# Transformer block: windowed attention, local convolution, layer norms and routed experts

A Trainium2 kernel in raw Bass, and a series of changes to it. Each change is traced through the code, then its result is given.

Every engine runs the same slot loop from `pipeline`: an unrolled head, a `Fori` over turns of `PERIOD` slots, and an unrolled tail. In slot `n` a stage handles the item that lies `LAG` slots back; a unit is eight windows, a strip has `UNITS` = 3 units, and a tile has two strips. TensorE forms projections, scores and value products in PSUM; ScalarE evacuates, exponentiates and places the bias; VectorE transposes and combines; GpSimd and the sync engine issue DMAs. Most SBUF buffers are rings of two slots chosen by `r % 2`. Order between engines comes from semaphores: a consumer waits for a count derived from its strip, unit or tile number, and a reuse of a slot in a two-slot ring comes after the reader two items back.

## The inputs

The reference program's inputs, by name, type and shape:

~~~text
x: float32 [8, 64, 96, 96]
L0_conv_qkv_w: float32 [96, 32]
L0_conv_lepe_w: float32 [32, 1, 3, 3]
L0_conv_bias_table: float32 [49, 8]
L0_ffn_router_w: float32 [64, 8]
L0_ffn_router_b: float32 [8]
L0_ffn_expert_w: float32 [8, 64, 64]
L0_ffn_expert_b: float32 [8, 64]
~~~

## The kernel

This version passes the check below. Parts that the changes do not touch are left out, as marked.

~~~python
from contextlib import ExitStack
import numpy as np
import concourse.bass as bass
from concourse import mybir
FP32 = mybir.dt.float32
BF16 = mybir.dt.bfloat16
ALU = mybir.AluOpType
ACT = mybir.ActivationFunctionType
AX = mybir.AxisListType
B, C, H, W = 8, 64, 96, 96
CH = C // 2
HEADS, HD = 8, 4
SP = 4
TOK = SP * SP
E = 8
ROLL = 2
STRIPS = H // SP
SPX = SP * W
WIN = W // SP
UW = 8
UNITS = WIN // UW
PAIRED = WIN // 2
UPAIR = UW // 2
HALFW = W // 2
UPX = UW * TOK
KEYS = 4 * TOK
UK = UW * KEYS
TSLOT = 2 * UNITS
TBLK = SPX // 128
GE = 2 * E
N_UNIT, N_STRIP, N_TILE = B * STRIPS * UNITS, B * STRIPS, B * STRIPS // 2
IMT = STRIPS // 2
LN1_EPS, LN2_EPS = 1e-6, 1e-5
LAG = dict(
    centre=0, variance=1, store_xn=2, load_strips=9, value=11, query_key=12,
    spread_k=13, turn_v=14, place_bias=15, spread_v=17, score=16, shift=17,
    turn_p=19, product=20, divide=23,
    store_z=24, load_halo=29, load_tile=33, conv=34, y_first=37, y_second=38, y_third=38, tile_sum=39, tile_variance=40, router=41, logits=44,
    take_logits=44, gates=45, gap_exp=46, turn_gates=47, pair_yn=47, store_gates=48, spread_gates=49,
    expert_bias=52, products=53, experts=54, tile_out=56)
PERIOD = STRIPS * UNITS
DEPTH = LAG["tile_out"]
HEAD = -(-DEPTH // PERIOD) * PERIOD
PAIRS = E // 2
PRODUCT_AT = {(0, 1): 0, (1, 0): 1, (1, 1): 2, (2, 0): 3}
EXPERT_AT = {(0, 0): 0, (1, 0): 1, (1, 1): 2, (2, 0): 3}
SIDES = (0, -1, 1)
HALO = 2 * SP + 2
BOTH, ROLLED, PLAIN = 0, 1, 2
def conv_rows(t):
    rows = [[(0, 2 * SP, BOTH)], [(0, 2 * SP, BOTH)]]
    if t == 0:
        rows = [[(0, 1, ROLLED), (1, 2, BOTH), (2, 3, PLAIN), (3, 2 * SP, BOTH)],
                [(0, 1, BOTH), (1, 2, PLAIN), (2, 2 * SP, BOTH)]]
    if t == IMT - 1:
        rows[1] = [(0, 2 * SP - 1, BOTH), (2 * SP - 1, 2 * SP, ROLLED)]
    return rows
class Slot:
    def __init__(self, number, turn=None):
        self.n, self.turn = number, turn
    def _item(self, lag, span, total):
        at = self.n - LAG[lag]
        if self.turn is None and not 0 <= at // span < total:
            return None
        k = at // span
        return (k if self.turn is None else self.turn * (PERIOD // span) + k), k
    def unit(self, lag):
        return self._item(lag, 1, N_UNIT)
    def strip(self, lag):
        return self._item(lag, UNITS, N_STRIP) if (self.n - LAG[lag]) % UNITS == 0 else None
    def in_strip(self, lag):
        got = self._item(lag, UNITS, N_STRIP)
        return got and (*got, (self.n - LAG[lag]) % UNITS)
    def tile(self, lag):
        return self._item(lag, TSLOT, N_TILE) if (self.n - LAG[lag]) % TSLOT == 0 else None
    def in_tile(self, lag):
        got = self._item(lag, TSLOT, N_TILE)
        return got and (*got, (self.n - LAG[lag]) % TSLOT)
    def image(self, r, per_image):
        return r // per_image if self.turn is None else self.turn + r // per_image
    def later(self, residue, least):
        assert self.turn is None or residue >= least
        return residue >= least
def strips_to(s, count):
    return min(count, N_STRIP) if s.turn is None else count
def tiles_to(s, count):
    return min(count, N_TILE) if s.turn is None else count
def units_to(s, count):
    return min(count, N_UNIT) if s.turn is None else count
def pipeline(eng, body):
    turns = (N_UNIT - HEAD) // PERIOD - 1
    for n in range(HEAD):
        body(Slot(n))
    with eng.Fori(0, turns) as turn:
        for n in range(HEAD, HEAD + PERIOD):
            body(Slot(n, turn))
    for n in range(HEAD + turns * PERIOD, N_UNIT + DEPTH + 1):
        body(Slot(n))
def _constants():
# ... lines 100 to 102 left out
    same64 = (p[:, None] // C == p[None, :] // C).astype(np.float32)
    parts = {
        "ident": np.eye(128),
        "centre": np.eye(128) - same64 / C,
        "mean": same64 / C,
        "mask_q": ((p[:, None] // 16 & 1) == np.arange(2)[None, :]) * HD ** -0.5,
        "mask_v": (p[:, None] // TOK % 2 == np.arange(2)[None, :]),
        "ones": (g[:, None] == o32 // HD % 4) & (p[:, None] // TOK % 2 == o32 // 16),
        "rank": np.tile(E - np.arange(E), (128, 1)),
        "eps1": np.full((128, 1), LN1_EPS),
        "eps2": np.full((128, 1), LN2_EPS),
    }
    return {name: a.astype(np.float32) for name, a in parts.items()}
def _place(parts):
    at, cols = {}, 0
    for name, a in parts.items():
        at[name] = (cols, a.shape[1])
        cols += a.shape[1]
    return at, cols
CONSTS = _constants()
TABLE_AT, TABLE_COLS = _place({**CONSTS, "wq": CONSTS["ident"], "wk": CONSTS["ident"], "wv": CONSTS["ident"],
# ... lines 124 to 128 left out
def tile_channels():
    return [half * CH + h * HEADS + a * 4 + m for m in range(4) for half in range(2) for h in range(HD) for a in range(2)]
def lay_tile(x):
    parts = x[:, tile_channels()].reshape(B, C, IMT, 2 * SP, 2, HALFW)
    return np.ascontiguousarray(parts.transpose(0, 2, 4, 1, 3, 5)).reshape(B, IMT, 128, SPX)
def unlay(out):
    parts = out.reshape(B, IMT, 2, C, 2 * SP, HALFW).transpose(0, 3, 1, 4, 2, 5).reshape(B, C, H, W)
    return np.ascontiguousarray(parts[:, np.argsort(tile_channels())])
def lay_tables(qkv_w, lepe_w, bias_table, router_w, router_b, expert_w, expert_b):
    t = np.zeros((128, TABLE_COLS), np.float32)
    def put(name, rows, col, value):
        at, n = TABLE_AT[name]
        t[:, at:at + n][rows, col] = value
    for name, a in CONSTS.items():
        put(name, slice(0, 128), slice(0, a.shape[1]), a)
    for g in range(4):
        roll, half = g // 2, g % 2
        rows = slice(g * CH, (g + 1) * CH)
        for place in range(HEADS):
            a, m = place // 4, place % 4
            head = (place - roll * ROLL) % HEADS
            for h in range(HD):
                for part, name in ((0, "wq"), (1, "wk")):
                    put(name, rows, g * CH + a * 16 + h * 4 + m, qkv_w[part * CH + h * HEADS + head])
                own = (h * HEADS + place - roll * ROLL) % CH
                put("wv", rows, g * CH + (m * 2 + a) * HD + h, qkv_w[2 * CH + own])
            for i in range(TOK):
                for y in range(2):
                    for j in range(TOK):
                        dr, dw = i // SP - j // SP + SP - 1, i % SP - j % SP + SP - 1
                        put("bias", g * CH + a * TOK + i, (m * 2 + y) * TOK + j, bias_table[dr * (2 * SP - 1) + dw, head])
    order = tile_channels()
# ... lines 161 to 184 left out
def metaformer_block(nc, x, x_tile, tables, out):
    ctx = ExitStack()
    with ctx:
        def sb(name, shape, dt=FP32):
            return ctx.enter_context(nc.sbuf_tensor(name, shape, dt))
        def sem(name):
            return ctx.enter_context(nc.semaphore(name))
        def sems(name):
            return [sem(name + "0"), sem(name + "1")]
        z = nc.dram_tensor("z", [B, 128, 2, H * HALFW], FP32, kind="Internal").ap()
        xn = nc.dram_tensor("xn", [B, C, H, W], FP32, kind="Internal").ap()
        gate_rows = nc.dram_tensor("gate_rows", [2, GE, SPX], FP32, kind="Internal").ap()
        table = sb("table", [128, TABLE_COLS])
        def const(name, rows=128):
            at, n = TABLE_AT[name]
            return table[0:rows, at:at + n]
# ... lines 201 to 204 left out
        halo = sb("halo", [128, 2, HALO * W])
        conv_w = sb("conv_w", [128, 3, 6, C])
        conv_parts = sb("conv_parts", [128, 2, 6, C])
        sq = sb("sq", [128, 2, SPX])
        rstd = sb("rstd", [128, 2, SPX])
        k_sb = sb("k_sb", [128, 2, SPX])
        v_sb = sb("v_sb", [128, 2, SPX])
        vt = sb("vt", [128, 2, PAIRED, HEADS, HD])
        qx = sb("qx", [128, 2, WIN, 2, TOK])
        kx = sb("kx", [128, 2, 4, SPX])
        vx = sb("vx", [128, 2, PAIRED, HEADS, 32])
        prob = sb("prob", [128, 4, UK])
        probT = sb("probT", [128, 2, PAIRED, 4, 32])
        row_max = sb("row_max", [128, 2, UW * 4])
        row_inv = sb("row_inv", [128, 2, SPX])
        fin = sb("fin", [128, 2, SPX])
        xt = sb("xt", [128, 2, SPX])
# ... lines 222 to 236 left out
        banks = [ctx.enter_context(nc.psum_tensor(f"bank{n}", [128, 512], FP32)) for n in range(8)]
        bank_s, bank_o, bank_d, bank_p, bank_c, bank_f = banks[0:2], banks[2], banks[3], banks[4:6], banks[6], banks[7]
        table_loaded = sem("table_loaded")
        x_loaded, xn_stored, xs_loaded = sems("x_loaded"), sems("xn_stored"), sems("xs_loaded")
        xc_made, xc_saved, sq_made, var_made = sem("xc_made"), sem("xc_saved"), sem("sq_made"), sem("var_made")
        ln_made, rstd_made, xn_made = sem("ln_made"), sem("rstd_made"), sem("xn_made")
        v_made = sem("v_made")
        conv_step, conv_w_made, halo_loaded, conv_made = sem("conv_step"), sem("conv_w_made"), sems("halo_loaded"), sem("conv_made")
        q_made, k_made, q_saved, k_saved = sem("q_made"), sem("k_made"), sem("q_saved"), sem("k_saved")
        v_copied, vt_made = sem("v_copied"), sem("vt_made")
        k_spread, v_spread, spread_cleared = sems("k_spread"), sem("v_spread"), sem("spread_cleared")
        banks_written, bias_made, bias_placed = sem("banks_written"), sem("bias_made"), sem("bias_placed")
        score_made, max_made, shifted = sem("score_made"), sem("max_made"), sem("shifted")
        exp_made, probT_made, pv_made = sem("exp_made"), sem("probT_made"), sem("pv_made")
        log_made, inv_made, fin_made = sem("log_made"), sem("inv_made"), sem("fin_made")
        z_stored, tile_loaded, out_stored = sems("z_stored"), sems("tile_loaded"), sems("out_stored")
        y_step, y_made = sem("y_step"), sem("y_made")
# ... lines 254 to 263 left out
        def wait_alone(eng, signal, count):
            eng.wait_ge(signal, count)
            eng.sem_inc(passed, 1)
        def windows(rows):
            return rows.rearrange("p (i n x) -> p n i x", i=SP, x=SP)
        def by_window(flat):
            return flat.rearrange("p (n i x) -> p n i x", i=SP, x=SP)
        def pair_columns(rows, at):
            return rows.rearrange("p (n m y j) -> p n y m j", m=4, y=2, j=TOK)[:, at // 2, at % 2]
        def out_window(rows, n):
            return rows.rearrange("p (i n x) -> p n i x", i=SP, x=SP)[:, n]
        def by_rows(flat, width):
            return flat.rearrange("p (i x) -> p i x", x=width)
        def tiles_loaded_to(s, r):
            last = r % IMT
            return s.image(r, IMT) * (30 + 2 * (r % 2)) + (last // 2 + 1) * 5 + (2 if last == IMT - 1 else 0)
        def halos_to(s, r):
            last = r % IMT
            return s.image(r, IMT) * 14 + (last // 2 + 1) * 2 + (2 if last >= IMT - 2 else 0)
        def per_row(flat):
            return flat.rearrange("p (r j) -> p r j", j=TOK)
        def over_keys(vec):
            return vec.unsqueeze(2).broadcast_to([128, UW * 4, TOK])
        MM = nc.tensor.matmul
        N_SPREAD_CLEARED = 2
        XS_DMAS, K_DMAS, V_PARTS, GATE_DMAS = 5, 8, 8, 2
        block = ctx.enter_context(nc.Block())
        @block.sync
        def _(sp):
            sp.dma_start(table[:, :], tables).then_inc(table_loaded, 16)
            x_flat = x.rearrange("b c r w -> b c (r w)")
            xn_flat = xn.rearrange("b c r w -> b c (r w)")
            def load_x(r, im):
                for half in range(2):
                    at = (r % IMT * (2 * SP) + half * SP) * W
                    sp.dma_start(xa[half * C:(half + 1) * C, r % 2, :],
                                 x_flat[bass.ds(im, 1)][:, :, at:at + SPX].rearrange("b c n -> c (b n)"))\
                        .then_inc(x_loaded[r % 2], 16)
            load_x(0, 0)
            def slot(s):
# ... lines 304 to 310 left out
                if ti := s.tile("store_xn"):
# ... lines 312 to 318 left out
                if ti := s.tile("load_strips"):
# ... lines 320 to 326 left out
                    im, ring, t = bass.ds(s.image(r, IMT), 1), r % 2, r % IMT
                    def put(rows, at, src_c, row, n):
                        sp.dma_start(xs[rows, 2 * ring:2 * ring + 2, :].rearrange("p a n -> p (a n)")[:, at * W:(at + n) * W],
                                     xn_flat[im][:, src_c, row * W:(row + n) * W]
                                     .rearrange("b c n -> c (b n)")).then_inc(xs_loaded[ring], 16)
# ... lines 332 to 342 left out
                if ti := s.tile("load_halo"):
# ... lines 344 to 347 left out
                    def put_halo(copy, at, row, n):
                        sp.dma_start(halo[copy * C:(copy + 1) * C, r % 2, at * W:(at + n) * W],
                                     xn_flat[im][:, :, row * W:(row + n) * W].rearrange("b c n -> c (b n)"))\
                            .then_inc(halo_loaded[r % 2], 16)
# ... lines 352 to 364 left out
                if ti := s.tile("load_tile"):
# ... lines 366 to 378 left out
                    sp.dma_start(xt[:, r % 2, :], x_tile[im][:, t].rearrange("b p n -> p (b n)"))\
                        .then_inc(tile_loaded[r % 2], 16)
                    def put_z(dst, roll, y, at, row, rows):
                        sp.dma_start(dst[y * C:(y + 1) * C, r % 2, at * HALFW:(at + rows) * HALFW],
                                     z_of[roll, y][:, :, row * HALFW:(row + rows) * HALFW]).then_inc(tile_loaded[r % 2], 16)
                    for y_ in range(2):
                        put_z(z0t, 0, y_, 0, t * (2 * SP), 2 * SP)
# ... lines 386 to 391 left out
                if ti := s.tile("store_gates"):
                    k, r = ti
                    wait_alone(sp, gateT_saved, k + 1)
                    if s.later(r, 2):
                        for p in range(PAIRS):
                            wait_alone(sp, gate_spread[p], (k - 1) * (GATE_DMAS * 16))
                    sp.dma_start(gate_rows[r % 2].rearrange("g (b n) -> b g n", b=TBLK), gateT[:, r % 2, :]).then_inc(gate_stored[r % 2], 16)
                if (ti := s.in_tile("spread_gates")) and ti[2] < PAIRS:
# ... lines 400 to 409 left out
                if ti := s.tile("tile_out"):
# ... lines 411 to 417 left out
            for p in range(2):
                sp.wait_ge(out_stored[p], N_TILE // 2 * 16)
        @block.gpsimd
        def _(pool):
            G = nc.gpsimd
            G.memset(kx[:, :, :, :].rearrange("p a c n -> p (a c n)"), 0.0).then_inc(spread_cleared, 1)
            G.memset(vx[:, :, :, :, :].rearrange("p a n k c -> p (a n k c)"), 0.0).then_inc(spread_cleared, 1)
            pool.wait_ge(spread_cleared, N_SPREAD_CLEARED)
            def slot(s):
                if st := s.strip("spread_k"):
                    k, r = st
                    wait_alone(pool, k_saved, k + 1)
                    if s.later(r, 2):
                        wait_alone(pool, score_made, (k - 1) * UNITS)
                    for m in range(4):
                        for at, to in ((0, C), (C, 0)):
                            pool.dma_start(kx[to + m:to + C:4, r % 2, m, :], k_sb[at + m:at + C:4, r % 2, :])\
                                .then_inc(k_spread[r % 2], 16)
                if ti := s.tile("pair_yn"):
                    k, r = ti
                    wait_alone(pool, yn_made, k + 1)
                    if s.later(r, 2):
                        wait_alone(pool, gx_made, (k - 1) * PAIRS)
                    for half in range(2):
                        for to in range(2):
                            pool.dma_start(yn_pair[to * C:(to + 1) * C, r % 2, half, :],
                                           yn[half * C:(half + 1) * C, r % 2, :]).then_inc(yn_paired[r % 2], 16)
            pipeline(pool, slot)
        @block.tensor
        def _(pe):
            pe.wait_ge(table_loaded, 16)
            pe.wait_ge(conv_w_made, 1)
            for p in range(2):
                MM(bank_s[p][:, :], const("ident"), table[:, 0:UK], start=True, stop=True).then_inc(banks_written, 1)
            def slot(s):
                ex = s.in_tile("experts")
                def expert(place):
                    p = ex and EXPERT_AT.get((ex[2], place))
                    if p is None:
                        return
                    k, r, _ = ex
                    pe.wait_ge(gx_made, k * PAIRS + (p + 1))
                    for half in range(2):
                        last = MM(bank_f[half * C:(half + 1) * C, 0:SPX], const("experts")[:, p * C:(p + 1) * C], gx[:, p % 2, half, :],
                                  start=False, stop=(p == PAIRS - 1), skip_group_check=True)
                    last.then_inc(expert_made, 1)
                if u := s.unit("score"):
                    n, r = u
                    k, kr, j = s.in_strip("score")
                    if j == 0:
                        pe.wait_ge(k_spread[kr % 2], (k // 2 + 1) * (K_DMAS * 16))
                        pe.wait_ge(q_saved, (k + 1) * 2)
                    wait_alone(pe, bias_placed, n + 1)
                    for w in range(UW):
                        win = j * UPAIR + w // 2 + w % 2 * PAIRED
                        for g in range(4):
                            at = slice(g * CH, g * CH + CH)
                            last = MM(pair_columns(bank_s[r % 2][at, :], w),
                                      qx[at, kr % 2, win, :, :].rearrange("p a i -> p (a i)"),
                                      kx[at, kr % 2, :, win * TOK:(win + 1) * TOK],
                                      start=False, stop=(w == UW - 1), skip_group_check=True)
                    last.then_inc(score_made, 1)
                if ti := s.tile("turn_gates"):
                    k, r = ti
# ... lines 482 to 485 left out
                if ti := s.tile("variance"):
                    k, r = ti
                    pe.wait_ge(sq_made, k + 1)
                    if s.later(r, 2):
                        pe.wait_ge(k_saved, 2 * k - 3)
                    MM(bank_p[1][:, 0:SPX], const("mean"), sq[:, r % 2, :], start=True, stop=True).then_inc(var_made, 1)
                if st := s.strip("value"):
                    k, r = st
                    pe.wait_ge(xs_loaded[r // 2 % 2], (k // 4 + 1) * (XS_DMAS * 16))
                    if r % 2:
                        pe.wait_ge(sq_made, tiles_to(s, (k - 1) // 2 + 3))
                    if ti := s.tile("router"):
                        pe.wait_ge(fln_made, ti[0] + 1)
                    MM(bank_p[0][:, 0:SPX], wv, xs[:, r % 4, :], start=True, stop=True).then_inc(v_made, 1)
                if st := s.strip("query_key"):
                    k, r = st
                    if (s.n - LAG["router"] - 1) % TSLOT == 0 and (ti := Slot(s.n - 1, s.turn).tile("router")):
                        pe.wait_ge(logitT_saved, ti[0] + 1)
                    if (s.n - LAG["logits"] - 1) % TSLOT == 0 and (ti := Slot(s.n - 1, s.turn).tile("logits")):
                        pe.wait_ge(logit_saved, ti[0] + 1)
                    if r % 2:
                        pe.wait_ge(ln_made, tiles_to(s, (k - 1) // 2 + 3))
                    wait_alone(pe, v_copied, k + 1)
                    for g in range(4):
                        at, to = slice(g * CH, g * CH + CH), slice((g + 2) % 4 * CH, (g + 2) % 4 * CH + CH)
                        q_last = MM(bank_p[0][at, 0:SPX], wq[at, at], xs[at, r % 4, :], start=True, stop=True)
                        k_last = MM(bank_p[1][to, 0:SPX], wk[at, at], xs[at, r % 4, :], start=True, stop=True)
                    q_last.then_inc(q_made, 1)
                    k_last.then_inc(k_made, 1)
                expert(1)
                if ti := s.tile("logits"):
# ... lines 517 to 519 left out
                    for blk in range(TBLK):
                        last = nc.tensor.transpose(bank_p[1][:, blk * GE:(blk + 1) * GE],
                                                   logitT[:, blk * 128:(blk + 1) * 128], const("ident", GE)[:, 0:GE])
                    last.then_inc(logit_made, 1)
                if (ti := s.in_tile("conv")) and ti[2] < len(SIDES):
                    k, r, side = ti
# ... lines 526 to 541 left out
                    if side == 2:
                        last.then_inc(conv_made, 1)
                if u := s.unit("product"):
                    n, r = u
                    k, kr, j = s.in_strip("product")
                    pe.wait_ge(probT_made, n + 1)
                    if j == 0:
                        pe.wait_ge(v_spread, (k + 1) * V_PARTS)
                        if s.later(kr, 1):
                            pe.wait_ge(fin_made, k)
                            pe.wait_ge(log_made, k)
                    for n in range(j * UPAIR, (j + 1) * UPAIR):
                        for a in range(2):
                            cols = slice(a * (SPX // 2), (a + 1) * (SPX // 2))
                            for m in range(4):
                                last = MM(out_window(bank_o[32 * m:32 * m + 32, cols], n), vx[:, kr % 2, n, m * 2 + a, :],
                                          probT[:, kr % 2, n, m, a * TOK:(a + 1) * TOK]
                                          .rearrange("p (i x) -> p i x", x=SP), start=True, stop=True)
                    if j == UNITS - 1:
                        for a in range(2):
                            cols = slice(a * (SPX // 2), (a + 1) * (SPX // 2))
                            for m in range(4):
                                last = MM(bank_d[32 * m:32 * m + 32, cols]
                                          .rearrange("p (i n x) -> p i n x", i=SP, x=SP), const("ones"),
                                          probT[:, kr % 2, :, m, a * TOK:(a + 1) * TOK]
                                          .rearrange("p n (i x) -> p i n x", x=SP), start=True, stop=True)
                    last.then_inc(pv_made, 1)
                if ti := s.tile("centre"):
                    k, r = ti
                    pe.wait_ge(x_loaded[r % 2], (k // 2 + 1) * 32)
                    if s.later(r, 2):
                        pe.wait_ge(q_saved, (2 * k - 3) * 2)
                    MM(bank_p[0][:, 0:SPX], const("centre"), xa[:, r % 2, :], start=True, stop=True).then_inc(xc_made, 1)
                if ti := s.tile("tile_sum"):
                    k, r = ti
                    pe.wait_ge(y_made, k + 1)
                    pe.wait_ge(k_saved, strips_to(s, 2 * k + 10))
                    MM(bank_p[1][:, 0:SPX], const("centre"), y[:, r % 4, :], start=True, stop=True).then_inc(fc_made, 1)
                if ti := s.tile("tile_variance"):
                    k, r = ti
                    pe.wait_ge(fsq_made, k + 1)
                    pe.wait_ge(q_saved, strips_to(s, 2 * k + 10) * 2)
                    MM(bank_p[0][:, 0:SPX], const("mean"), ysq[:, :], start=True, stop=True).then_inc(fvar_made, 1)
                if ti := s.tile("router"):
                    k, r = ti
# ... lines 587 to 591 left out
                if ti := s.tile("expert_bias"):
# ... lines 593 to 601 left out
        def _(act):
            S = nc.scalar
            S.preload_act_table_set("natural_log_exp_and_others")
            act.wait_ge(table_loaded, 16)
            act.wait_ge(banks_written, 2)
            S.activation(bias_tile[:, :, :], const("bias").unsqueeze(1).broadcast_to([128, UPAIR, 2 * KEYS]),
                         ACT.Copy).then_inc(bias_made, 1)
            act.wait_ge(bias_made, 1)
            act.wait_ge(spread_cleared, N_SPREAD_CLEARED)
            def slot(s):
                if ti := s.tile("gap_exp"):
                    act.wait_ge(gap_made, ti[0] + 1)
                    S.activation(gate_vec[:, 2, :], gate_vec[:, 2, :], ACT.Exp).then_inc(gap_exp, 1)
                if st := s.strip("divide"):
                    k, r = st
                    act.wait_ge(pv_made, (k + 1) * UNITS)
                    if s.later(r, 2):
                        act.wait_ge(fin_made, k - 1)
                    S.activation(row_inv[:, r % 2, :], bank_d[:, 0:SPX], ACT.Ln).then_inc(log_made, 1)
                    act.wait_ge(log_made, k + 1)
                    S.activation(row_inv[:, r % 2, :], row_inv[:, r % 2, :], ACT.Exp, scale=-1.0).then_inc(inv_made, 1)
                if ti := s.tile("turn_gates"):
                    k, r = ti
                    act.wait_ge(gateT_made, k + 1)
                    if s.later(r, 2):
                        act.wait_ge(expert_made, (k - 1) * PAIRS)
                    S.activation(gateT[:, r % 2, :], bank_p[1][0:TBLK * GE, 0:128], ACT.Copy).then_inc(gateT_saved, 1)
                if ti := s.tile("variance"):
                    k, r = ti
                    act.wait_ge(var_made, k + 1)
                    S.activation(rstd[:, r % 2, :], bank_p[1][:, 0:SPX], ACT.Ln, bias=const("eps1")).then_inc(ln_made, 1)
                    act.wait_ge(ln_made, k + 1)
                    S.activation(rstd[:, r % 2, :], rstd[:, r % 2, :], ACT.Exp, scale=-0.5).then_inc(rstd_made, 1)
                if st := s.strip("value"):
                    k, r = st
                    act.wait_ge(v_made, k + 1)
                    if s.later(r, 2):
                        act.wait_ge(vt_made, k - 1)
                    S.activation(by_window(v_sb[:, r % 2, :]), windows(bank_p[0][:, 0:SPX]), ACT.Copy).then_inc(v_copied, 1)
                if u := s.unit("shift"):
                    n, r = u
                    act.wait_ge(shifted, n + 1)
                    S.activation(prob[:, r % 4, :], prob[:, r % 4, :], ACT.Exp).then_inc(exp_made, 1)
                if st := s.in_strip("spread_v"):
                    k, r, j = st
                    if j == 0:
                        act.wait_ge(vt_made, k + 1)
                        if s.later(r, 2):
                            act.wait_ge(pv_made, (k - 1) * UNITS)
                    for part in range(3 * j, min(3 * j + 3, V_PARTS)):
                        g, y_ = part // 2, part % 2
                        at, col = slice(g * CH, g * CH + CH), y_ * TOK + g * HD
                        S.activation(vx[at, r % 2, :, :, col:col + HD].rearrange("p n k h -> p (n k) h"),
                                     vt[at, r % 2, :, :, :].rearrange("p n k h -> p (n k) h"), ACT.Copy,
                                     scale=const("mask_v")[at, y_:y_ + 1]).then_inc(v_spread, 1)
                if u := s.unit("place_bias"):
                    n, r = u
                    if s.later(r, 2):
                        act.wait_ge(shifted, n - 1)
                    S.activation(bank_s[r % 2][:, :], bias_tile[:, :, :].rearrange("p n k -> p (n k)"),
                                 ACT.Copy).then_inc(bias_placed, 1)
                if st := s.strip("query_key"):
                    k, r = st
                    if s.later(r, 2):
                        act.wait_ge(score_made, (k - 1) * UNITS)
                    act.wait_ge(q_made, k + 1)
                    for a in range(2):
                        S.activation(qx[:, r % 2, :, a, :].rearrange("p n (r w) -> p n r w", w=SP),
                                     windows(bank_p[0][:, 0:SPX]), ACT.Copy,
                                     scale=const("mask_q")[:, a:a + 1]).then_inc(q_saved, 1)
                if st := s.strip("query_key"):
                    k, r = st
                    act.wait_ge(k_made, k + 1)
                    if s.later(r, 2):
                        act.wait_ge(k_spread[r % 2], k // 2 * (K_DMAS * 16))
                    S.activation(by_window(k_sb[:, r % 2, :]), windows(bank_p[1][:, 0:SPX]),
                                 ACT.Copy).then_inc(k_saved, 1)
                if ti := s.tile("centre"):
                    k, r = ti
                    act.wait_ge(xc_made, k + 1)
                    S.activation(xa[:, r % 2, :], bank_p[0][:, 0:SPX], ACT.Copy).then_inc(xc_saved, 1)
                    S.activation(sq[:, r % 2, :], bank_p[0][:, 0:SPX], ACT.Square).then_inc(sq_made, 1)
                if ti := s.tile("tile_sum"):
                    k, r = ti
                    act.wait_ge(fc_made, k + 1)
                    if s.later(r, 2):
                        act.wait_ge(yn_paired[r % 2], k // 2 * 64)
                    S.activation(yn[:, r % 2, :], bank_p[1][:, 0:SPX], ACT.Copy).then_inc(fc_saved, 1)
                    S.activation(ysq[:, :], bank_p[1][:, 0:SPX], ACT.Square).then_inc(fsq_made, 1)
                if ti := s.tile("tile_variance"):
                    k, r = ti
                    act.wait_ge(fvar_made, k + 1)
                    S.activation(yrstd[:, :], bank_p[0][:, 0:SPX], ACT.Ln, bias=const("eps2")).then_inc(fln_made, 1)
                    act.wait_ge(fln_made, k + 1)
                    S.activation(yrstd[:, :], yrstd[:, :], ACT.Exp, scale=-0.5).then_inc(frstd_made, 1)
                if ti := s.tile("router"):
                    k, r = ti
                    act.wait_ge(logitT_made, k + 1)
                    S.activation(logitT[:, :], bank_p[1][0:GE, 0:SPX], ACT.Identity,
                                 bias=const("router_bias", GE)).then_inc(logitT_saved, 1)
            pipeline(act, slot)
        @block.vector
        def _(dve):
            V = nc.vector
            dve.wait_ge(table_loaded, 16)
            for which, name in ((0, "plain"), (1, "rolled")):
                V.tensor_tensor(conv_parts[:, which, :, :], const("taps_" + name).rearrange("p (t c) -> p t c", c=C),
                                const("v_" + name).unsqueeze(1).broadcast_to([128, 6, C]), ALU.mult)\
                    .then_inc(conv_step, 1)
            dve.wait_ge(conv_step, 2)
            for which in (BOTH, ROLLED, PLAIN):
                V.tensor_tensor(conv_w[:, which, :, :], conv_parts[:, 0, :, :], conv_parts[:, 1, :, :],
# ... lines 714 to 718 left out
            GT = TBLK * 2
            def per_e(v):
                return v.rearrange("p (t e) -> p t e", e=E)
            def wide(vec):
                return vec.unsqueeze(2).broadcast_to([128, GT, E])
# ... lines 724 to 726 left out
            GATE_SPLIT, GATE_STEPS = 12, 17
# ... lines 728 to 763 left out
            def slot(s):
                working = s.in_tile("gates")
                def gate_work(*steps):
                    if working and working[2] < 2:
                        for at in range(*steps[working[2]]):
                            gate_step_of(s, working[0], working[1], at)
                ex = s.in_tile("products")
                def gate_product(place):
                    p = ex and PRODUCT_AT.get((ex[2], place))
                    if p is None:
                        return
                    k, r, _ = ex
                    dve.wait_ge(gate_spread[p], (k + 1) * (GATE_DMAS * 16))
                    if p == 0:
                        dve.wait_ge(yn_paired[r % 2], (k // 2 + 1) * 64)
                    if r * PAIRS + p >= 2:
                        dve.wait_ge(expert_made, k * PAIRS + p - 1)
                    V.tensor_tensor(gx[:, p % 2, :, :], gate_wide[:, p, :, :], yn_pair[:, r % 2, :, :], ALU.mult)\
                        .then_inc(gx_made, 1)
# ... lines 783 to 795 left out
                if yt := s.tile("tile_out"):
# ... lines 797 to 801 left out
                if st := s.strip("divide"):
                    k, r = st
                    dve.wait_ge(inv_made, k + 1)
                    if s.later(r, 2):
                        dve.wait_ge(z_stored[r % 2], k // 2 * 16)
                    V.tensor_tensor(fin[:, r % 2, :], bank_o[:, 0:SPX], row_inv[:, r % 2, :], ALU.mult).then_inc(fin_made, 1)
                gate_work((2, 3), (13, 14))
                if st := s.strip("turn_v"):
                    k, r = st
                    dve.wait_ge(v_copied, k + 1)
                    if s.later(r, 2):
                        dve.wait_ge(v_spread, (k - 1) * V_PARTS)
                    V.transpose(vt[:, r % 2, :, :, :].rearrange("p n k h -> p (n k h)"),
                                v_sb[:, r % 2, :].rearrange("p (y n j) -> p n y j", y=2, j=TOK)).then_inc(vt_made, 1)
                if yt := s.tile("y_first"):
                    k, r = yt
                    dve.wait_ge(tile_loaded[r % 2], tiles_loaded_to(s, r) * 16)
                    if s.later(r, 4):
                        dve.wait_ge(y_out_made, k - 3)
                    dve.wait_ge(conv_made, k + 1)
                    V.tensor_tensor(y[:, r % 4, :], bank_c[:, 0:SPX], xt[:, r % 2, :], ALU.add).then_inc(y_step, 1)
                if yt := s.tile("router"):
# ... lines 824 to 826 left out
                if ti := s.tile("take_logits"):
                    k, r = ti
                    dve.wait_ge(logit_made, k + 1)
                    V.tensor_copy(logits[:, :], bank_p[1][:, 0:TBLK * GE]).then_inc(logit_saved, 1)
                gate_work((3, 4), (14, 15))
                if yt := s.tile("y_second"):
# ... lines 833 to 837 left out
                if yt := s.tile("y_third"):
# ... lines 839 to 842 left out
                if u := s.unit("turn_p"):
# ... lines 844 to 846 left out
                    if j == 0 and s.later(kr, 2):
                        dve.wait_ge(pv_made, (k - 1) * UNITS)
                    V.transpose(probT[:, kr % 2, j * UPAIR:(j + 1) * UPAIR, :, :].rearrange("p n m i -> p (n m i)"),
                                prob[:, r % 4, :]).then_inc(probT_made, 1)
                gate_work((8, 10), (0, 0))
                if ti := s.tile("variance"):
# ... lines 853 to 857 left out
def kernel(**inputs):
# ... lines 859 to 871 left out
    args = [nc.dram_tensor(name, a.shape, _mybir.dt.from_np(a.dtype), kind="ExternalInput").ap()
            for name, a in arrays.items()]
    args.append(nc.dram_tensor("out_y", (B, IMT, 128, SPX), _mybir.dt.float32, kind="ExternalOutput").ap())
# ... lines 875 to 878 left out
~~~

## The check

Each version is built for the chip and then run in the instruction-level simulator with its race detector on. The run must end, and the outputs must be finite and agree with the reference within bounds. A version can fail by a data race (a PSUM bank conflict among them), a semaphore race, a deadlock, NaN or inf, wrong values, a read of memory that it has not written, or a refusal by the build. The simulator fills memory that was never written with NaN and refuses most reads of bytes that still belong to an earlier tile.

## Change 1, to the kernel above

This one passes the check and is taken as given; a later change starts from it.

~~~diff
--- before.py
+++ after.py
@@ -421,7 +421,7 @@
         def _(pool):
             G = nc.gpsimd
             G.memset(kx[:, :, :, :].rearrange("p a c n -> p (a c n)"), 0.0).then_inc(spread_cleared, 1)
-            G.memset(vx[:, :, :, :, :].rearrange("p a n k c -> p (a n k c)"), 0.0).then_inc(spread_cleared, 1)
+            G.memset(vx[:, :, :, :, :].rearrange("p a c n k -> p (a c n k)"), 0.0).then_inc(spread_cleared, 1)
             pool.wait_ge(spread_cleared, N_SPREAD_CLEARED)
             def slot(s):
                 if st := s.strip("spread_k"):
~~~

## Change 2, to the kernel above

~~~diff
--- before.py
+++ after.py
@@ -151,7 +151,7 @@
                 for part, name in ((0, "wq"), (1, "wk")):
                     put(name, rows, g * CH + a * 16 + h * 4 + m, qkv_w[part * CH + h * HEADS + head])
                 own = (h * HEADS + place - roll * ROLL) % CH
-                put("wv", rows, g * CH + (m * 2 + a) * HD + h, qkv_w[2 * CH + own])
+                put("wv", rows, g * CH + h * HEADS + m * 2 + a, qkv_w[2 * CH + own])
             for i in range(TOK):
                 for y in range(2):
                     for j in range(TOK):
~~~

The change reorders the columns of `wv` within each group of `CH`, from place-major with `h` innermost to `h`-major with place innermost. Two things are to be checked: whether the channel order that `V.transpose` puts into `vt` matches its `HEADS, HD` axes, and whether `vx[:, kr % 2, n, m * 2 + a, :]` gives `product` the values of the head whose probabilities it multiplies.

`value` multiplies `xs` by `wv`, so column `c` of a group of 32 becomes partition `c` of that group in `v_sb`. The Trainium skill's page "VectorE: DVE Perf Modes" says the VectorE transpose works in 32×32 blocks, so `V.transpose` puts partition `c` at position `c` of each pair's 32 elements in `vt`. The buffer is declared `[128, 2, PAIRED, HEADS, HD]`, which reads position `c` as head `c // 4`, component `c % 4`. With q = `m * 2 + a`, the new line stores component `h` of q at `c` = 8h + q. The declaration needs 4q + h. These agree only where 3q = 7h, for (q, h) = (0, 0) and (7, 3): two channels of 32.

The ScalarE copies in `spread_v` keep the `n k h` axes, so `vx[:, kr % 2, n, m * 2 + a, :]` takes positions 4q to 4q + 3. For `m` = `a` = 0 these are `c` = 0 to 3, now component 0 of q = 0, 1, 2 and 3. They meet `probT[:, kr % 2, n, m, a * TOK:(a + 1) * TOK]`, the probabilities of q = 0 alone. The attention output is finite but mixes values of other heads.

Verdict: it gives wrong values.

Result: the version gave wrong values.

~~~text
output 0 (8, 64, 96, 96): relative error 2.513e-01 (under 2e-2 is asked for); farthest at (1, 5, 45, 62): -1.4637250900268555 for 2.4595675468444824
~~~

## Change 3, on top of change 1

~~~diff
--- before.py
+++ after.py
@@ -151,7 +151,7 @@
                 for part, name in ((0, "wq"), (1, "wk")):
                     put(name, rows, g * CH + a * 16 + h * 4 + m, qkv_w[part * CH + h * HEADS + head])
                 own = (h * HEADS + place - roll * ROLL) % CH
-                put("wv", rows, g * CH + (m * 2 + a) * HD + h, qkv_w[2 * CH + own])
+                put("wv", rows, g * CH + h * HEADS + m * 2 + a, qkv_w[2 * CH + own])
             for i in range(TOK):
                 for y in range(2):
                     for j in range(TOK):
@@ -209,10 +209,10 @@
         rstd = sb("rstd", [128, 2, SPX])
         k_sb = sb("k_sb", [128, 2, SPX])
         v_sb = sb("v_sb", [128, 2, SPX])
-        vt = sb("vt", [128, 2, PAIRED, HEADS, HD])
+        vt = sb("vt", [128, 2, HD, PAIRED, HEADS])
         qx = sb("qx", [128, 2, WIN, 2, TOK])
         kx = sb("kx", [128, 2, 4, SPX])
-        vx = sb("vx", [128, 2, PAIRED, HEADS, 32])
+        vx = sb("vx", [128, 2, 32, PAIRED, HEADS])
         prob = sb("prob", [128, 4, UK])
         probT = sb("probT", [128, 2, PAIRED, 4, 32])
         row_max = sb("row_max", [128, 2, UW * 4])
@@ -244,7 +244,7 @@
         conv_step, conv_w_made, halo_loaded, conv_made = sem("conv_step"), sem("conv_w_made"), sems("halo_loaded"), sem("conv_made")
         q_made, k_made, q_saved, k_saved = sem("q_made"), sem("k_made"), sem("q_saved"), sem("k_saved")
         v_copied, vt_made = sem("v_copied"), sem("vt_made")
-        k_spread, v_spread, spread_cleared = sems("k_spread"), sem("v_spread"), sem("spread_cleared")
+        k_spread, v_spread, spread_cleared = sems("k_spread"), sems("v_spread"), sem("spread_cleared")
         banks_written, bias_made, bias_placed = sem("banks_written"), sem("bias_made"), sem("bias_placed")
         score_made, max_made, shifted = sem("score_made"), sem("max_made"), sem("shifted")
         exp_made, probT_made, pv_made = sem("exp_made"), sem("probT_made"), sem("pv_made")
@@ -286,7 +286,7 @@
             return vec.unsqueeze(2).broadcast_to([128, UW * 4, TOK])
         MM = nc.tensor.matmul
         N_SPREAD_CLEARED = 2
-        XS_DMAS, K_DMAS, V_PARTS, GATE_DMAS = 5, 8, 8, 2
+        XS_DMAS, K_DMAS, V_DMAS, GATE_DMAS = 5, 8, 8, 2
         block = ctx.enter_context(nc.Block())
         @block.sync
         def _(sp):
@@ -433,6 +433,17 @@
                         for at, to in ((0, C), (C, 0)):
                             pool.dma_start(kx[to + m:to + C:4, r % 2, m, :], k_sb[at + m:at + C:4, r % 2, :])\
                                 .then_inc(k_spread[r % 2], 16)
+                if st := s.strip("spread_v"):
+                    k, r = st
+                    wait_alone(pool, vt_made, k + 1)
+                    if s.later(r, 2):
+                        wait_alone(pool, pv_made, (k - 1) * UNITS)
+                    for g in range(4):
+                        for y_ in range(2):
+                            at, col = g * CH + y_ * TOK, y_ * TOK + g * HD
+                            pool.dma_start(vx[at:at + TOK, r % 2, col:col + HD, :, :].rearrange("p h n k -> p (h n k)"),
+                                           vt[at:at + TOK, r % 2, :, :, :].rearrange("p h n k -> p (h n k)"))\
+                                .then_inc(v_spread[r % 2], 16)
                 if ti := s.tile("pair_yn"):
                     k, r = ti
                     wait_alone(pool, yn_made, k + 1)
@@ -546,7 +557,7 @@
                     k, kr, j = s.in_strip("product")
                     pe.wait_ge(probT_made, n + 1)
                     if j == 0:
-                        pe.wait_ge(v_spread, (k + 1) * V_PARTS)
+                        pe.wait_ge(v_spread[kr % 2], (k // 2 + 1) * (V_DMAS * 16))
                         if s.later(kr, 1):
                             pe.wait_ge(fin_made, k)
                             pe.wait_ge(log_made, k)
@@ -554,7 +565,7 @@
                         for a in range(2):
                             cols = slice(a * (SPX // 2), (a + 1) * (SPX // 2))
                             for m in range(4):
-                                last = MM(out_window(bank_o[32 * m:32 * m + 32, cols], n), vx[:, kr % 2, n, m * 2 + a, :],
+                                last = MM(out_window(bank_o[32 * m:32 * m + 32, cols], n), vx[:, kr % 2, :, n, m * 2 + a],
                                           probT[:, kr % 2, n, m, a * TOK:(a + 1) * TOK]
                                           .rearrange("p (i x) -> p i x", x=SP), start=True, stop=True)
                     if j == UNITS - 1:
@@ -607,7 +618,6 @@
             S.activation(bias_tile[:, :, :], const("bias").unsqueeze(1).broadcast_to([128, UPAIR, 2 * KEYS]),
                          ACT.Copy).then_inc(bias_made, 1)
             act.wait_ge(bias_made, 1)
-            act.wait_ge(spread_cleared, N_SPREAD_CLEARED)
             def slot(s):
                 if ti := s.tile("gap_exp"):
                     act.wait_ge(gap_made, ti[0] + 1)
@@ -642,18 +652,6 @@
                     n, r = u
                     act.wait_ge(shifted, n + 1)
                     S.activation(prob[:, r % 4, :], prob[:, r % 4, :], ACT.Exp).then_inc(exp_made, 1)
-                if st := s.in_strip("spread_v"):
-                    k, r, j = st
-                    if j == 0:
-                        act.wait_ge(vt_made, k + 1)
-                        if s.later(r, 2):
-                            act.wait_ge(pv_made, (k - 1) * UNITS)
-                    for part in range(3 * j, min(3 * j + 3, V_PARTS)):
-                        g, y_ = part // 2, part % 2
-                        at, col = slice(g * CH, g * CH + CH), y_ * TOK + g * HD
-                        S.activation(vx[at, r % 2, :, :, col:col + HD].rearrange("p n k h -> p (n k) h"),
-                                     vt[at, r % 2, :, :, :].rearrange("p n k h -> p (n k) h"), ACT.Copy,
-                                     scale=const("mask_v")[at, y_:y_ + 1]).then_inc(v_spread, 1)
                 if u := s.unit("place_bias"):
                     n, r = u
                     if s.later(r, 2):
@@ -810,8 +808,8 @@
                     k, r = st
                     dve.wait_ge(v_copied, k + 1)
                     if s.later(r, 2):
-                        dve.wait_ge(v_spread, (k - 1) * V_PARTS)
-                    V.transpose(vt[:, r % 2, :, :, :].rearrange("p n k h -> p (n k h)"),
+                        dve.wait_ge(v_spread[r % 2], k // 2 * (V_DMAS * 16))
+                    V.transpose(vt[:, r % 2, :, :, :].rearrange("p h n k -> p n h k"),
                                 v_sb[:, r % 2, :].rearrange("p (y n j) -> p n y j", y=2, j=TOK)).then_inc(vt_made, 1)
                 if yt := s.tile("y_first"):
                     k, r = yt
~~~

The change reorders `wv`, `vt` and `vx`, and replaces the masked ScalarE copies of `spread_v` by sixteen-partition GpSimd DMAs counted on two `v_spread` semaphores. Two things are to be checked: whether the `wv` order, the `V.transpose` output, the DMAs and the `product` slice agree on every element of `vx`, and whether the `vt_made`, `pv_made` and `v_spread` waits order every reuse of `vt` and `vx`.

`wv` now puts component `h` of head `m * 2 + a` at channel 8h + `m * 2 + a`. `V.transpose` writes through `"p h n k -> p n h k"`, so each pair's 32 channels land as `h` (4) by `k` (8), and `k` is `m * 2 + a`. From each of 16 partitions of `vt`, a DMA copies 4 × 12 × 8 = 384 elements in `h n k` order to `col:col + HD` of `vx`. Only the partitions of window half `y_` are written, so the cleared rows stay zero without a mask. `vx[:, kr % 2, :, n, m * 2 + a]` then reads 32 columns of the right head.

GpSimd waits for `vt_made` at `k + 1` before reading `vt`, and for `pv_made` at `(k - 1) * UNITS`, products through strip k − 2, before overwriting `vx`. Eight DMAs add 128 to `v_spread[r % 2]`. `product` waits for `(k // 2 + 1) * 128`, and `turn_v` for `k // 2 * 128`, all earlier readers of that `vt` slot. Strip k + 2 issues only after strip k's products, so two strips never fill one count together. GpSimd itself waited on `spread_cleared`. Its `pv_made` wait closes no circle: it stands in slot 3k + 17, the products it counts end in slot 3k + 16, and the `spread_k` and `spread_v` DMAs that TensorE needs up to there were issued in earlier slots.

Verdict: it passes the check.

Result: the version passed the check.

## Change 4, to the kernel above

~~~diff
--- before.py
+++ after.py
@@ -208,8 +208,7 @@
         sq = sb("sq", [128, 2, SPX])
         rstd = sb("rstd", [128, 2, SPX])
         k_sb = sb("k_sb", [128, 2, SPX])
-        v_sb = sb("v_sb", [128, 2, SPX])
-        vt = sb("vt", [128, 2, PAIRED, HEADS, HD])
+        v_sb = sb("v_sb", [128, 2, 3, PAIRED, TOK])
         qx = sb("qx", [128, 2, WIN, 2, TOK])
         kx = sb("kx", [128, 2, 4, SPX])
         vx = sb("vx", [128, 2, PAIRED, HEADS, 32])
@@ -243,7 +242,7 @@
         v_made = sem("v_made")
         conv_step, conv_w_made, halo_loaded, conv_made = sem("conv_step"), sem("conv_w_made"), sems("halo_loaded"), sem("conv_made")
         q_made, k_made, q_saved, k_saved = sem("q_made"), sem("k_made"), sem("q_saved"), sem("k_saved")
-        v_copied, vt_made = sem("v_copied"), sem("vt_made")
+        v_copied = sem("v_copied")
         k_spread, v_spread, spread_cleared = sems("k_spread"), sem("v_spread"), sem("spread_cleared")
         banks_written, bias_made, bias_placed = sem("banks_written"), sem("bias_made"), sem("bias_placed")
         score_made, max_made, shifted = sem("score_made"), sem("max_made"), sem("shifted")
@@ -280,13 +279,17 @@
         def halos_to(s, r):
             last = r % IMT
             return s.image(r, IMT) * 14 + (last // 2 + 1) * 2 + (2 if last >= IMT - 2 else 0)
+        def padded(three):
+            flat = three.rearrange("p z n j -> p (z n j)")
+            own, other = flat[:, 0:SPX], flat[:, SPX // 2:SPX // 2 + SPX]
+            return bass.AP(own.tensor, own.offset, [own.ap[0], [TOK, WIN], [SPX // 2, 2], [1, TOK]])
         def per_row(flat):
             return flat.rearrange("p (r j) -> p r j", j=TOK)
         def over_keys(vec):
             return vec.unsqueeze(2).broadcast_to([128, UW * 4, TOK])
         MM = nc.tensor.matmul
-        N_SPREAD_CLEARED = 2
-        XS_DMAS, K_DMAS, V_PARTS, GATE_DMAS = 5, 8, 8, 2
+        N_SPREAD_CLEARED = 3
+        XS_DMAS, K_DMAS, V_PARTS, GATE_DMAS = 5, 8, 4, 2
         block = ctx.enter_context(nc.Block())
         @block.sync
         def _(sp):
@@ -422,6 +425,7 @@
             G = nc.gpsimd
             G.memset(kx[:, :, :, :].rearrange("p a c n -> p (a c n)"), 0.0).then_inc(spread_cleared, 1)
             G.memset(vx[:, :, :, :, :].rearrange("p a n k c -> p (a n k c)"), 0.0).then_inc(spread_cleared, 1)
+            G.memset(v_sb[:, :, :, :, :].rearrange("p a z n j -> p (a z n j)"), 0.0).then_inc(spread_cleared, 1)
             pool.wait_ge(spread_cleared, N_SPREAD_CLEARED)
             def slot(s):
                 if st := s.strip("spread_k"):
@@ -505,7 +509,7 @@
                         pe.wait_ge(logit_saved, ti[0] + 1)
                     if r % 2:
                         pe.wait_ge(ln_made, tiles_to(s, (k - 1) // 2 + 3))
-                    wait_alone(pe, v_copied, k + 1)
+                    wait_alone(pe, v_copied, (k + 1) * 2)
                     for g in range(4):
                         at, to = slice(g * CH, g * CH + CH), slice((g + 2) % 4 * CH, (g + 2) % 4 * CH + CH)
                         q_last = MM(bank_p[0][at, 0:SPX], wq[at, at], xs[at, r % 4, :], start=True, stop=True)
@@ -636,24 +640,15 @@
                     k, r = st
                     act.wait_ge(v_made, k + 1)
                     if s.later(r, 2):
-                        act.wait_ge(vt_made, k - 1)
-                    S.activation(by_window(v_sb[:, r % 2, :]), windows(bank_p[0][:, 0:SPX]), ACT.Copy).then_inc(v_copied, 1)
+                        act.wait_ge(v_spread, (k - 1) * V_PARTS)
+                    for y_ in range(2):
+                        S.activation(v_sb[:, r % 2, 2 * y_, :, :].rearrange("p n (i x) -> p n i x", x=SP),
+                                     windows(bank_p[0][:, 0:SPX])[:, y_ * PAIRED:(y_ + 1) * PAIRED], ACT.Copy)\
+                            .then_inc(v_copied, 1)
                 if u := s.unit("shift"):
                     n, r = u
                     act.wait_ge(shifted, n + 1)
                     S.activation(prob[:, r % 4, :], prob[:, r % 4, :], ACT.Exp).then_inc(exp_made, 1)
-                if st := s.in_strip("spread_v"):
-                    k, r, j = st
-                    if j == 0:
-                        act.wait_ge(vt_made, k + 1)
-                        if s.later(r, 2):
-                            act.wait_ge(pv_made, (k - 1) * UNITS)
-                    for part in range(3 * j, min(3 * j + 3, V_PARTS)):
-                        g, y_ = part // 2, part % 2
-                        at, col = slice(g * CH, g * CH + CH), y_ * TOK + g * HD
-                        S.activation(vx[at, r % 2, :, :, col:col + HD].rearrange("p n k h -> p (n k) h"),
-                                     vt[at, r % 2, :, :, :].rearrange("p n k h -> p (n k) h"), ACT.Copy,
-                                     scale=const("mask_v")[at, y_:y_ + 1]).then_inc(v_spread, 1)
                 if u := s.unit("place_bias"):
                     n, r = u
                     if s.later(r, 2):
@@ -704,6 +699,7 @@
         def _(dve):
             V = nc.vector
             dve.wait_ge(table_loaded, 16)
+            dve.wait_ge(spread_cleared, N_SPREAD_CLEARED)
             for which, name in ((0, "plain"), (1, "rolled")):
                 V.tensor_tensor(conv_parts[:, which, :, :], const("taps_" + name).rearrange("p (t c) -> p t c", c=C),
                                 const("v_" + name).unsqueeze(1).broadcast_to([128, 6, C]), ALU.mult)\
@@ -806,13 +802,16 @@
                         dve.wait_ge(z_stored[r % 2], k // 2 * 16)
                     V.tensor_tensor(fin[:, r % 2, :], bank_o[:, 0:SPX], row_inv[:, r % 2, :], ALU.mult).then_inc(fin_made, 1)
                 gate_work((2, 3), (13, 14))
-                if st := s.strip("turn_v"):
-                    k, r = st
-                    dve.wait_ge(v_copied, k + 1)
-                    if s.later(r, 2):
-                        dve.wait_ge(v_spread, (k - 1) * V_PARTS)
-                    V.transpose(vt[:, r % 2, :, :, :].rearrange("p n k h -> p (n k h)"),
-                                v_sb[:, r % 2, :].rearrange("p (y n j) -> p n y j", y=2, j=TOK)).then_inc(vt_made, 1)
+                if st := s.in_strip("turn_v"):
+                    k, r, j = st
+                    if j == 0:
+                        dve.wait_ge(v_copied, (k + 1) * 2)
+                        if s.later(r, 2):
+                            dve.wait_ge(pv_made, (k - 1) * UNITS)
+                    for g in range(2 * j, min(2 * j + 2, V_PARTS)):
+                        at = slice(g * CH, g * CH + CH)
+                        V.transpose(vx[at, r % 2, :, :, :].rearrange("p n k (y m) -> p y (n k) m", y=2)
+                                    [:, :, :, g * HD:(g + 1) * HD], padded(v_sb[at, r % 2, :, :, :])).then_inc(v_spread, 1)
                 if yt := s.tile("y_first"):
                     k, r = yt
                     dve.wait_ge(tile_loaded[r % 2], tiles_loaded_to(s, r) * 16)
~~~

The change drops `vt` and the ScalarE `spread_v` copies, and has VectorE transpose a zero-padded `v_sb` straight into `vx`. Two things are to be checked: whether the `pv_made` count awaited in `turn_v` needs only `turn_p` work that VectorE issues earlier, and whether `padded` and the `vx` output pattern pair each window with zeros in the other sixteen partitions.

In slot 20 VectorE reaches `turn_v` for strip 2 (3 · 2 + 14) with j = 0. Since r = 2, it executes `dve.wait_ge(pv_made, (k - 1) * UNITS)`, a wait for 3. The third increment of `pv_made` comes from `product` of unit 2, which first waits for `probT_made` at 3. `probT_made` is raised by `turn_p` at lag 19: unit 0 in slot 19, unit 1 in slot 20, unit 2 in slot 21. Within a slot the `turn_p` code stands after `turn_v`, so only unit 0 has been turned.

The circle closes: VectorE holds at `pv_made` 3; TensorE has finished only unit 0, so `pv_made` is 1; `product` of unit 1 needs `probT_made` 2; that increment sits behind the held wait on VectorE's in-order queue.

The second place is consistent. `padded` steps 16 per window and 192 per half, so windows 0 to 11 pair with the cleared middle third behind them and windows 12 to 23 with it in front. The `vx` pattern takes them as y = 0 and y = 1. Strips 0 and 1 have used it; strip 2 is held before its first transpose.

Verdict: it deadlocks.

Result: the version deadlocked.

~~~text
DeadlockException: Deadlock detected!
simulate(): machine quiescent with 54 timeline(s) still parked — deadlock:
  core 0 I-107: parked on SemWait { wait: SyncWait { sync_type: semaphore, id: 140, ant_name: Some("fin_made"), wait_mode: sem_ge_imm, wait_value: Some(1), wait_reg: None }, receive_overhead_ns: 0 }
  core 0 I-24560: parked on SemWait { wait: SyncWait { sync_type: semaphore, id: 134, ant_name: Some("shifted"), wait_mode: sem_ge_imm, wait_value: Some(5), wait_reg: None }, receive_overhead_ns: 8 }
  core 0 I-24562: parked on DeviceAcquire { device: Engine { engine: Activation, component: WAIT_STAGE }, role: OTHER, parts: DeviceParts { mask: 65535, mode: 0 } }
  core 0 I-24564: parked on DeviceAcquire { device: Engine { engine: Activation, component: WAIT_STAGE }, role: OTHER, parts: DeviceParts { mask: 65535, mode: 0 } }
[cut]
~~~
